# Rework of the overlap between attention tail, token scatter, expert row loading and the ordering of the accumulating output sends

A Trainium2 kernel in raw Bass, reviewed for correctness before it was run.

## The reference

~~~python
import numpy as np
import jax
import jax.numpy as jnp
def _softmax(x, axis=-1):
    return jax.nn.softmax(x, axis=axis)
def _gelu(x):
    return jax.nn.gelu(x, approximate=True)
def _silu(x):
    return jax.nn.silu(x)
def _sigmoid(x):
    return jax.nn.sigmoid(x)
def _layernorm(x, axis=-1, eps=1e-05):
    m = jnp.mean(x, axis=axis, keepdims=True)
    v = jnp.var(x, axis=axis, keepdims=True)
    return (x - m) / jnp.sqrt(v + eps)
def _scatter_add(tgt, idx, src, axis=0):
    return tgt.at[idx].add(src)
def _segment_sum(src, seg, n):
    return jax.ops.segment_sum(src, seg, n)
kernel_name = 'mk_prb_d1_jaxref_r4_f0e1e1'
def setup_inputs(seed: int=0):
    np.random.seed(seed)
    _w = jnp.asarray
    def _L0_attn_setup():
        import jax, jax.numpy as jnp
        import numpy as np
        D_MODEL = 256
        N_HEADS = 16
        D_HEAD = D_MODEL // N_HEADS
        EPS = 1e-05
        @jax.custom_vjp
        def spike(x):
            return (x >= 0).astype(x.dtype)
        def _spike_fwd(x):
            return (spike(x), x)
        def _spike_bwd(x, g):
            return (g / (1.0 + (jnp.pi * x) ** 2),)
        spike.defvjp(_spike_fwd, _spike_bwd)
        def lif(x, v_th):
            return spike(x - v_th)
        def layer_norm(x, g, b):
            mu = jnp.mean(x, axis=-1, keepdims=True)
            var = jnp.mean((x - mu) ** 2, axis=-1, keepdims=True)
            return (x - mu) * jax.lax.rsqrt(var + EPS) * g + b
        def log_pe_bias(n_q, n_k):
            pos_q = jnp.arange(n_q)[:, None]
            pos_k = jnp.arange(n_k)[None, :]
            dist = jnp.abs(pos_q - pos_k).astype(jnp.float32)
            max_len = max(n_q, n_k)
            bias = jnp.ceil(jnp.log2((max_len - 1) / (dist + 1.0)))
            return jnp.maximum(bias, 0.0)
        key = jax.random.key(seed)
        ks = jax.random.split(key, 16)
        D = D_MODEL
        std = 1.0 / np.sqrt(D)
        inp = {'query': jax.random.normal(ks[0], (2, 512, D), dtype=jnp.float32), 'Wq': jax.random.normal(ks[1], (D, D), dtype=jnp.float32) * std, 'bq': jnp.zeros((D,), jnp.float32), 'Wk': jax.random.normal(ks[2], (D, D), dtype=jnp.float32) * std, 'bk': jnp.zeros((D,), jnp.float32), 'Wv': jax.random.normal(ks[3], (D, D), dtype=jnp.float32) * std, 'bv': jnp.zeros((D,), jnp.float32), 'Wo': jax.random.normal(ks[4], (D, D), dtype=jnp.float32) * std, 'bo': jnp.zeros((D,), jnp.float32), 'gq': jnp.ones((D,), jnp.float32), 'betaq': jnp.zeros((D,), jnp.float32), 'gk': jnp.ones((D,), jnp.float32), 'betak': jnp.zeros((D,), jnp.float32), 'gv': jnp.ones((D,), jnp.float32), 'betav': jnp.zeros((D,), jnp.float32), 'go': jnp.ones((D,), jnp.float32), 'betao': jnp.zeros((D,), jnp.float32), 'scale': jnp.asarray(np.sqrt(1.0 / D_HEAD), jnp.float32)}
        return inp
    _L0_attn_in = _L0_attn_setup()
    def _L0_ffn_setup():
        import jax, jax.numpy as jnp
        import numpy as np
        E = 8
        H = 256
        D = 256
        TOP_K = 2
        key = jax.random.key(seed)
        k0, k1, k2, k3 = jax.random.split(key, 4)
        x = jax.random.normal(k0, (1, 512, H), dtype=jnp.float32)
        router_w = jax.random.normal(k1, (E, H), dtype=jnp.float32) * (1.0 / np.sqrt(H))
        up_proj = jax.random.normal(k2, (E, H, 2 * D), dtype=jnp.float32) * (1.0 / np.sqrt(H))
        down_proj = jax.random.normal(k3, (E, D, H), dtype=jnp.float32) * (1.0 / np.sqrt(D))
        return {'x': x, 'router_w': router_w, 'up_proj': up_proj, 'down_proj': down_proj}
    _L0_ffn_in = _L0_ffn_setup()
    _d = {'L0_attn_query': _L0_attn_in['query'], 'L0_attn_Wq': _L0_attn_in['Wq'], 'L0_attn_bq': _L0_attn_in['bq'], 'L0_attn_Wk': _L0_attn_in['Wk'], 'L0_attn_bk': _L0_attn_in['bk'], 'L0_attn_Wv': _L0_attn_in['Wv'], 'L0_attn_bv': _L0_attn_in['bv'], 'L0_attn_Wo': _L0_attn_in['Wo'], 'L0_attn_bo': _L0_attn_in['bo'], 'L0_attn_gq': _L0_attn_in['gq'], 'L0_attn_betaq': _L0_attn_in['betaq'], 'L0_attn_gk': _L0_attn_in['gk'], 'L0_attn_betak': _L0_attn_in['betak'], 'L0_attn_gv': _L0_attn_in['gv'], 'L0_attn_betav': _L0_attn_in['betav'], 'L0_attn_go': _L0_attn_in['go'], 'L0_attn_betao': _L0_attn_in['betao'], 'L0_attn_scale': _L0_attn_in['scale'], 'L0_ffn_router_w': _L0_ffn_in['router_w'], 'L0_ffn_up_proj': _L0_ffn_in['up_proj'], 'L0_ffn_down_proj': _L0_ffn_in['down_proj']}
    _x0 = _d['L0_attn_query']
    _d['L0_attn_query'] = jax.random.normal(jax.random.fold_in(jax.random.key(seed), 1), (2, 2048, 256), dtype=_x0.dtype)
    del _x0
    return _d
def reference(L0_attn_query, L0_attn_Wq, L0_attn_bq, L0_attn_Wk, L0_attn_bk, L0_attn_Wv, L0_attn_bv, L0_attn_Wo, L0_attn_bo, L0_attn_gq, L0_attn_betaq, L0_attn_gk, L0_attn_betak, L0_attn_gv, L0_attn_betav, L0_attn_go, L0_attn_betao, L0_attn_scale, L0_ffn_router_w, L0_ffn_up_proj, L0_ffn_down_proj):
    def _L0_attn_ref(query, Wq, bq, Wk, bk, Wv, bv, Wo, bo, gq, betaq, gk, betak, gv, betav, go, betao, scale):
        import jax, jax.numpy as jnp
        import numpy as np
        D_MODEL = 256
        N_HEADS = 16
        D_HEAD = D_MODEL // N_HEADS
        EPS = 1e-05
        @jax.custom_vjp
        def spike(x):
            return (x >= 0).astype(x.dtype)
        def _spike_fwd(x):
            return (spike(x), x)
        def _spike_bwd(x, g):
            return (g / (1.0 + (jnp.pi * x) ** 2),)
        spike.defvjp(_spike_fwd, _spike_bwd)
        def lif(x, v_th):
            return spike(x - v_th)
        def layer_norm(x, g, b):
            mu = jnp.mean(x, axis=-1, keepdims=True)
            var = jnp.mean((x - mu) ** 2, axis=-1, keepdims=True)
            return (x - mu) * jax.lax.rsqrt(var + EPS) * g + b
        def log_pe_bias(n_q, n_k):
            pos_q = jnp.arange(n_q)[:, None]
            pos_k = jnp.arange(n_k)[None, :]
            dist = jnp.abs(pos_q - pos_k).astype(jnp.float32)
            max_len = max(n_q, n_k)
            bias = jnp.ceil(jnp.log2((max_len - 1) / (dist + 1.0)))
            return jnp.maximum(bias, 0.0)
        B, N, D = query.shape
        H, Dh = (N_HEADS, D_HEAD)
        Q = lif(layer_norm(query @ Wq.T + bq, gq, betaq), 1.0)
        K = lif(layer_norm(query @ Wk.T + bk, gk, betak), 1.0)
        V = lif(layer_norm(query @ Wv.T + bv, gv, betav), 1.0)
        Q = Q.reshape(B, N, H, Dh).transpose(0, 2, 1, 3)
        K = K.reshape(B, N, H, Dh).transpose(0, 2, 1, 3)
        V = V.reshape(B, N, H, Dh).transpose(0, 2, 1, 3)
        qk = jnp.einsum('bhld,bhmd->bhlm', Q, K)
        q_sum = Q.sum(-1, keepdims=True)
        k_sum = K.sum(-1, keepdims=True)
        hamming = q_sum + jnp.swapaxes(k_sum, 2, 3) - 2.0 * qk
        attn = Dh - hamming + log_pe_bias(N, N)[None, None]
        out = jnp.einsum('bhlm,bhmd->bhld', attn * scale, V)
        out = lif(out, 0.5)
        out = out.transpose(0, 2, 1, 3).reshape(B, N, D)
        out = lif(layer_norm(out @ Wo.T + bo, go, betao), 1.0)
        return out
    def _L0_ffn_ref(x, router_w, up_proj, down_proj):
        import jax, jax.numpy as jnp
        import numpy as np
        E = 8
        H = 256
        D = 256
        TOP_K = 2
        B, T, _ = x.shape
        xt = x.reshape(-1, H)
        N = xt.shape[0]
        logits = jnp.einsum('nh,eh->ne', xt, router_w)
        probs = jax.nn.softmax(logits, axis=-1)
        scores, expert_idx = jax.lax.top_k(probs, TOP_K)
        scores = scores / jnp.sum(scores, axis=-1, keepdims=True)
        gate = jnp.zeros((N, E), dtype=xt.dtype).at[jnp.arange(N)[:, None], expert_idx].add(scores)
        h = jnp.einsum('nh,ehd->end', xt, up_proj)
        hidden = jax.nn.silu(h[..., :D]) * h[..., D:]
        out_e = jnp.einsum('end,edh->enh', hidden, down_proj)
        out = jnp.einsum('ne,enh->nh', gate, out_e)
        return out.reshape(B, T, H)
    x = L0_attn_query
    xn = _layernorm(x, axis=-1)
    x = x + _L0_attn_ref(xn, L0_attn_Wq, L0_attn_bq, L0_attn_Wk, L0_attn_bk, L0_attn_Wv, L0_attn_bv, L0_attn_Wo, L0_attn_bo, L0_attn_gq, L0_attn_betaq, L0_attn_gk, L0_attn_betak, L0_attn_gv, L0_attn_betav, L0_attn_go, L0_attn_betao, L0_attn_scale) + _L0_ffn_ref(xn, L0_ffn_router_w, L0_ffn_up_proj, L0_ffn_down_proj)
    return x
_drawn_inputs = setup_inputs
def setup_inputs(seed=0):
    import zlib
    import numpy as np
    out = dict(_drawn_inputs(seed))
    spreads = {'L0_attn_bq': (0.0, 0.1),
     'L0_attn_bk': (0.0, 0.1),
     'L0_attn_bv': (0.0, 0.1),
     'L0_attn_bo': (0.0, 0.1),
     'L0_attn_gq': (1.0, 0.2),
     'L0_attn_betaq': (0.0, 0.1),
     'L0_attn_gk': (1.0, 0.2),
     'L0_attn_betak': (0.0, 0.1),
     'L0_attn_gv': (1.0, 0.2),
     'L0_attn_betav': (0.0, 0.1),
     'L0_attn_go': (1.0, 0.2),
     'L0_attn_betao': (0.0, 0.1)}
    factors = {}
    for name, (base, spread) in spreads.items():
        noise = np.random.default_rng([zlib.crc32(name.encode()), seed]).standard_normal(out[name].shape)
        drawn = base * np.exp(spread * noise) if base else spread * noise
        out[name] = jnp.asarray(drawn.astype(out[name].dtype))
    for name, factor in factors.items():
        out[name] = (out[name] * factor).astype(out[name].dtype)
    return out
~~~

## The kernel before

This version passed the check below.

Parts that the change does not touch are left out, as marked.

~~~python
from contextlib import ExitStack
import numpy as np
import concourse.bass as bass
from concourse import mybir
F32 = mybir.dt.float32
F32R = mybir.dt.float32r
BF16 = mybir.dt.bfloat16
FP16 = mybir.dt.float16
I32 = mybir.dt.int32
ALU = mybir.AluOpType
ACT = mybir.ActivationFunctionType
AXX = mybir.AxisListType.X
P = 128
B, N, D = 2, 2048, 256
HEAD = 16
E, F = 8, 256
NT = B * N // P
NB = N // P
KC = D // P
G3, G4 = 3, 4
TOPK = 2
SLOT_TILES = (B * N * TOPK + E * (P - 1)) // P
QUADS = (SLOT_TILES - 1) // 4
SLOTS = SLOT_TILES * P
PADS = SLOTS - B * N * TOPK
PC = PADS // P
ROW = D + 4
X_CHUNKS = [(0, 4), (4, 8), (8, 16), (16, 24), (24, NT)]
RG = 4
EP = KC + 1
PIECES = E * EP
PW = 2 * F
EPS = 1e-5
BIG = 1.0e38
BELOW_ALL = -3.0e38
OFFSETS = [0, 1, -1, 2, -2, 4, -4, 8, -8]
WARM = 16
POOL_PIECES = 8
LGT_PIECE, BIAS_PIECE, RT_PIECE, XT_PIECE = 9, 13, 15, 17
XT_TILES = NT - RG
LEAD = 3
RING = 4
JUNK = 4
FREED, FREED_MORE = 14, 22
SCATTERED = 26
LATE_PIECES = {6 + 3 * k: POOL_PIECES + k for k in range(6)}
ATTENTION_PIECES = {1 + k: POOL_PIECES + 6 + k for k in range(PIECES - POOL_PIECES - 6)}
FIRST_ROWS = 14
def near_blocks(a):
    return [k for k in OFFSETS if 0 <= a + k < NB]
def spiking_moe(nc, x, w_all, w_first, router, bias, gain, beta, scale, experts, ident, ident_b, toep, far_map, far_pick,
                head_mask, before, route_const, pad_mark, out):
    with ExitStack() as ctx:
        def sem(name):
            return ctx.enter_context(nc.semaphore(name))
        slot_x = nc.dram_tensor("slot_x", (SLOTS, ROW), F32, kind="Internal").ap()
        vec_d = nc.dram_tensor("vec_d", (2, G4 * D), F32, kind="Internal").ap()
# ... lines 58 to 64 left out
        ctx.enter_context(nc.sbuf_tensor("arena", [P, room], F32))
        ends = {}
        def place_in(start):
            at = [start]
            def put(name, shape, dt=F32):
# ... lines 70 to 82 left out
        id_f = keep("id_f", [P, P])
        id_b = keep("id_b", [P, P], BF16)
        ones_r = keep("ones_r", [P, P], F32R)
        half_s = keep("half_s", [P, P], BF16)
        pick_s = keep("pick_s", [P, far_pick.shape[1]], BF16)
        mask_s = keep("mask_s", [P, P], BF16)
        neg_half = keep("neg_half", [P, NT])
        gate = keep("gate", [P, 4])
        half_gate = keep("half_gate", [P, 4])
        landed = keep("landed", [P, SLOT_TILES, 4], I32)
        pad_row = keep("pad_row", [P, ROW])
        last_row = keep("last_row", [P, 4])
        pos = keep("pos", [P, TOPK, NT], I32)
        owner_f = keep("owner_f", [P, SLOT_TILES])
        owner = keep("owner", [P, SLOT_TILES], I32)
        pad_i = keep("pad_i", [P, PC], I32)
        eps_c = keep("eps_c", [P, 1])
        ssq, veps, std, inv_std = (keep(n, [P, 2, 2 * G3]) for n in ("ssq", "veps", "std", "inv_std"))
        rstd = keep("rstd", [P, 2, B])
        junk = keep("junk", [P, JUNK, D], BF16)
# ... lines 103 to 151 left out
        per_e = put("per_e", [P, 8, E])
        per_i = put("per_i", [P, 2, E], I32)
        owner_w = put("owner_w", [P, SLOT_TILES, E])
        pad_w = put("pad_w", [P, PC, E])
        gwork = put("gwork", [P, 4, NT])
        pad_f = put("pad_f", [P, PC])
        rc = put("rc", [P, route_const.shape[1]])
        put = place_in(r_q + 4 * NT * E * 4 + NT * E * 2)
        first_f = put("first_f", [P, SLOT_TILES])
        landed_w = put("landed_w", [P, SLOT_TILES, 4], I32)
        assert (SLOT_TILES * 5 + 32) * 4 <= 3 * E * NT * 4
        r_a = max(ends[r_q], ends[r_v])
        put = place_in(r_a)
        w_h = put("w_h", [P, KC, G3 * D], F32R)
        w0_r = place_in(r_a + KC * G3 * D * 4)("w0_r", [P, G3 * D])
        w_l = put("w_l", [P, KC, G3 * D], F32R)
        r_e = r_a + 2 * KC * G3 * D * 4
        ew_f = put("ew_f", [P, 2, PW])
        ex = place_in(r_e)("ex", [P, 4, ROW])
        assert ends[r_e] >= ends[r_a]
        put = place_in(r_a)
        gact = put("gact", [P, 2, F])
        hid = put("hid", [P, 2, F])
        hidT_h = put("hidT_h", [P, 2, KC, P], F32R)
        hidT_l = put("hidT_l", [P, 2, KC, P], F32R)
        ey = put("ey", [P, 4, D])
        r_b = ends[r_e]
        put = place_in(r_b)
        xT_h = put("xT_h", [P, RING, KC, P], F32R)
        xT_l = put("xT_l", [P, RING, KC, P], F32R)
        qk_spk = put("qk_spk", [P, 4, 2, D], BF16)
        before_s = put("before_s", [P, P], BF16)
        ones_b = put("ones_b", [P, P], BF16)
        put = place_in(r_b)
        exT_h = put("exT_h", [P, 2, KC, P], F32R)
        exT_l = put("exT_l", [P, 2, KC, P], F32R)
        banks = [ctx.enter_context(nc.psum_tensor(f"bank{i}", [P, 512], F32)) for i in range(8)]
        def part(bank, h):
            return banks[bank][:, D * h:D * h + D]
        x_ps = [banks[i] for i in range(4)]
        lgT_ps = [banks[4], banks[5]]
        lg_ps = banks[7]
        rank_ps = banks[7]
        proj_ps = [[part(3 * r + i // 2, i % 2) for i in range(2 * G3)] for r in range(2)]
        q_ps = banks[6][:, 0:P].bitcast(BF16)
        kv_ps = banks[7]
# ... lines 198 to 204 left out
        w_ps = [banks[4], banks[5]]
        def spk(a):
            return qT[:, a * B:(a + 1) * B, :]
        names = """vec_in bias_in const_in router_in ident_in scale_in w_in small_in toep_in
            base_in w_based row0_gone ones_in pool_set ones_set two_set two_out two_back w_summed b_summed w_signed w_halved w_parted wo_parted b_signed b_halved bias_set
            xstat_done xvar_done xrstd_done xn_done xs_ready x_turned xT_ready logitsT logitsT_set routed
            chosen_set ranked gap_set gate_exp gates_set placed pads_placed pads_marked pads_done scattered
            q_turned xh_set xl_set qT_set proj_done ssq_done std_done heron spk_done kv_done
            piece_h piece_l pool_piece far_built far_set half_summed kv_set
            ex_turned exh_set exl_set sends_begun up_done gact_done hid_done hid_turned hidh_set hidl_set down_done ey_done dest_done
            dve_order pool_order w_gone
            s_done o_done o_turned oT_set out_proj w_ssq w_var w_rstd w_spk spk_added scattered_first scattered_more gate_half gate_set landed_set""".split()
        names.append("eps_set")
        s = {n: sem(n) for n in names}
        x_in = [sem(f"x_in{c}") for c in range(len(X_CHUNKS))]
        piece_in = [sem(f"piece_in{i}") for i in range(2)]
        ex_in = [sem(f"ex_in{i}") for i in range(4)]
        y_out = [sem(f"y_out{i}") for i in range(4)]
        x_back = [sem(f"x_back{u}") for u in range(4)]
        out_done = [sem(f"out_done{u}") for u in range(4)]
        def num(i):
            return isinstance(i, int)
        def early(t, n):
            return num(t) and t < n
        def cut(ap2, start, width):
            return ap2[:, start:start + width] if num(start) else ap2[:, bass.ds(start, width)]
        def entry(t, i):
# ... lines 232 to 237 left out
        PAIR = [(0, 0), (0, 1), (0, 2), (1, 2), (1, 0), (1, 1)]
# ... lines 239 to 262 left out
        def _(sp):
            for c, (lo, hi) in enumerate(X_CHUNKS):
                for b in range(B):
                    sp.dma_start(xn[:, lo + b:hi:B, 0:D], x_pairs[:, lo // B:hi // B, b, :]).then_inc(x_in[c], 16)
            sp.wait_ge(s["two_set"], 1)
            sp.dma_start(vec_d.rearrange("i (p j) -> p i j", p=P), two_col[:, :, :]).then_inc(s["two_out"], 16)
            sp.wait_ge(s["two_out"], 16)
            sp.dma_start(thr_r[:, :], vec_d[0].partition_broadcast(P)).then_inc(s["two_back"], 16)
            sp.dma_start(sgn_r[:, :], vec_d[1].partition_broadcast(P)).then_inc(s["two_back"], 16)
            def load_piece(n, u):
                if not early(n, 2):
                    sp.wait_ge(s["pool_piece"], n - 1)
                sp.dma_start(ew_f[:, u, :], entry(pieces, n)).then_inc(piece_in[u], 16)
            loop(sp, POOL_PIECES + 2, 2, lambda n, m: load_piece(n, m % 2), peel=4)
            def load_late(n):
                sp.wait_ge(s["piece_l"], n - 1 - POOL_PIECES)
                sp.dma_start(ew_f[:, n % 2, :], pieces[:, n]).then_inc(piece_in[n % 2], 16)
            for n in range(POOL_PIECES + 2, POOL_PIECES + len(LATE_PIECES)):
                load_late(n)
            sp.wait_ge(s["scattered_first"], 16 * TOPK * FREED)
            sp.dma_start(toep_s[:, :, :], toep).then_inc(s["toep_in"], 16)
            sp.dma_start(far_s[:, :], far_map).then_inc(s["toep_in"], 16)
            def load_tile(j, slot):
                if not early(j, 4):
                    sp.wait_ge(s["ex_turned"], j - 3)
                    sp.wait_ge(s["dest_done"], j - 3)
                    sp.wait_ge(s["gate_set"], j - 3)
                sp.dma_start(ex[:, slot, :], entry(slot_x_tiles, j)).then_inc(ex_in[slot], 16)
            def store_block(a):
                sp.wait_ge(s["spk_added"], a + 1)
                sp.dma_start(out_pairs[:, a], xo[:, a % 4, :, :]).then_inc(out_done[a % 4], 16)
            sp.wait_ge(s["scattered_more"], 16 * TOPK * (FREED_MORE - FREED))
            for a in range(NB):
                if a >= 4:
                    sp.wait_ge(out_done[a % 4], 16 * (a // 4))
                sp.dma_start(xo[:, a % 4, :, :], x_pairs[:, a, :, :]).then_inc(x_back[a % 4], 16)
                if a + 1 in ATTENTION_PIECES:
                    load_late(ATTENTION_PIECES[a + 1])
                if a >= 3:
                    store_block(a - 3)
                if a == FIRST_ROWS:
                    sp.wait_ge(s["scattered"], 16 * TOPK * (NT - FREED_MORE))
                    sp.wait_ge(s["pads_done"], 16 * PC)
                    sp.wait_ge(s["piece_l"], PIECES - POOL_PIECES)
                    for j in range(4):
                        load_tile(j, j)
            for a in range(NB - 3, NB):
                store_block(a)
            for j in range(4, 8):
                load_tile(j, j % 4)
            with sp.Fori(0, QUADS - 2) as i:
                for u in range(4):
                    load_tile(i * 4 + (8 + u), u)
            for j in range(4 * QUADS, SLOT_TILES):
                load_tile(j, j % 4)
            for r in range(4):
                sp.wait_ge(y_out[r], 16 + 16 * len(range(r, SLOT_TILES, 4)))
        @block.scalar
        def _(act):
            act.dma_start(g_col[:, 0, :], gain.rearrange("(p j) -> p j", p=P)).then_inc(s["vec_in"], 16)
            act.dma_start(g_col[:, 1, :], beta.rearrange("(p j) -> p j", p=P)).then_inc(s["vec_in"], 16)
            act.dma_start(id_f[:, :], ident).then_inc(s["ident_in"], 16)
            act.dma_start(w_rt[:, :, :], router.rearrange("(c k) n -> k c n", k=P)).then_inc(s["router_in"], 16)
            act.dma_start(w_f[:, :, :], w_all.rearrange("(c k) n -> k c n", k=P)).then_inc(s["w_in"], 16)
            act.dma_start(w0_r[:, :], w_first.partition_broadcast(P)).then_inc(s["base_in"], 16)
            act.dma_start(bias_f[:, :], bias).then_inc(s["bias_in"], 16)
# ... lines 329 to 359 left out
            def keep_xh(t):
                if t % RG == 0:
                    act.wait_ge(s["ones_in"], t // RG + 1)
                if t >= RING:
                    act.wait_ge(s["proj_done"], G3 * (t - RING + 1))
                nc.scalar.activation(flat2(xT_h[:, t % RING, :, :]), xT_of(t), ACT.Copy).then_inc(s["xh_set"], 1)
            def piece_upper(n):
# ... lines 367 to 409 left out
            def project(t):
                even = t % 2 == 0
                if even:
                    act.wait_ge(s["b_summed"] if t == 0 else s["ssq_done"], 1 if t == 0 else G3 * t)
                act.wait_ge(s["proj_done"], G3 * t + (2 if even else 1))
                squares(t, 0 if even else 2)
                if t >= 4:
# ... lines 417 to 424 left out
                if not even:
                    act.wait_ge(s["proj_done"], G3 * t + 3)
                    squares(t, 4)
                    if t == 1:
# ... lines 429 to 445 left out
            def keep_exh(j, m):
                act.wait_ge(s["ex_turned"], j + 1)
                nc.scalar.activation(flat2(exT_h[:, m % 2, :, :]), ex_ps[m % 2], ACT.Copy).then_inc(s["exh_set"], 1)
            def keep_hidh(j, m):
                act.wait_ge(s["hid_turned"], j + 1)
                nc.scalar.activation(flat2(hidT_h[:, m % 2, :, :]), hT_ps[m % 2], ACT.Copy).then_inc(s["hidh_set"], 1)
            def keep_y(j, m, stored):
                act.wait_ge(s["down_done"], j + 1)
                act.wait_ge(s["gate_set"], j + 1)
                act.wait_ge(y_out[m % 4], 16 * (stored + 1) if num(stored) else stored * 16 + 16)
                nc.scalar.activation(ey[:, m % 4, :], y_ps[m % 2], ACT.Copy, scale=gate[:, m % 4:m % 4 + 1]).then_inc(s["ey_done"], 1)
            def expert(j, m, i):
                gate_act(j, m)
                if not (num(j) and j >= SLOT_TILES - 2):
                    keep_exh(j + 2, m + 2)
                if not early(j, 1):
                    keep_hidh(j - 1, m - 1)
                if not early(j, 2):
                    keep_y(j - 2, m - 2, i - 1 if m % 4 < 2 else i)
            def keep_oT(a):
                act.wait_ge(s["o_turned"], a + 1)
                if a >= 2:
                    act.wait_ge(s["out_proj"], B * (a - 1))
                nc.scalar.activation(oT[:, a % 2, :, :].rearrange("p c k -> p (c k)"), o_ps[a % 2], ACT.Copy).then_inc(s["oT_set"], 1)
            def out_squares(a):
                if a >= 2:
                    act.wait_ge(s["w_var"], a - 1)
                if a == 0:
                    act.wait_ge(s["ssq_done"], G3 * NT)
                else:
                    act.wait_ge(s["w_ssq"], B * a)
                act.wait_ge(s["out_proj"], B * (a + 1))
                for b in range(B):
                    nc.scalar.activation(junk[:, b, :], w_ps[a % 2][:, b * D:(b + 1) * D], ACT.Square,
                                         accum_out=ssq[:, a % 2, b:b + 1]).then_inc(s["w_ssq"], 1)
            for t in (NT - 4, NT - 3, NT - 2):
                keep_qT(t, t)
# ... lines 483 to 509 left out
        def _(pool):
# ... lines 511 to 515 left out
            def settled():
                pool.wait_ge(s["pool_order"], order[0])
            step(g.memset(neg_half[:, :], -0.5))
            g.memset(ones_b[:, :], 1.0).then_inc(s["ones_set"], 1)
# ... lines 520 to 527 left out
            settled()
            pool.dma_start(pad_row[:, D:ROW], pad_mark[:, 0:4]).then_inc(s["pads_marked"], 16)
            pool.dma_start(last_row[:, :], pad_mark[:, 4:8]).then_inc(s["pads_marked"], 16)
            def first_rstd(c):
                pool.wait_ge(s["xvar_done"], c + 1)
                cols = slice(*X_CHUNKS[c])
                g.tensor_tensor(xrstd[:, cols], xvar[:, cols], neg_half[:, cols], ALU.pow).then_inc(s["xrstd_done"], 1)
            def piece_lower(n, m):
                pool.wait_ge(s["piece_h"], n + 1)
                g.tensor_tensor(piece(n, 1), ew_f[:, m % 2, :], piece(n, 0).bitcast(F32), ALU.subtract).then_inc(s["pool_piece"], 1)
            def subtract_base(c):
                g.tensor_tensor(w_f[:, c, 0:G3 * D], w_f[:, c, 0:G3 * D], w0_r[:, :], ALU.subtract).then_inc(s["w_based"], 1)
            def set_ones(group):
                pool.wait_ge(s["logitsT"], group + 1)
                n = RG if (group + 1) * RG <= XT_TILES else RG // 2
                for t in range(0, RG, n):
# ... lines 544 to 547 left out
            first_rstd(1)
            pool.wait_ge(s["w_in"], 16)
            pool.wait_ge(s["base_in"], 16)
            subtract_base(1)
            pool.wait_ge(s["w_based"], 1)
            g.memset(w0_r[0:1, :], 0.0).then_inc(s["row0_gone"], 1)
            pool.wait_ge(s["row0_gone"], 1)
            subtract_base(0)
            for c in range(2, len(X_CHUNKS) - 1):
# ... lines 557 to 559 left out
            for n in range(1, POOL_PIECES):
                if n < 4:
                    set_ones(n - 1)
                if n == 4:
                    for group in range(3, NT // RG):
                        set_ones(group)
                    pool.wait_ge(s["w_halved"], 2 * KC)
                    g.tensor_tensor(wo_l[:, :, :], w_f[:, :, G3 * D:], wo_h[:, :, :].bitcast(F32), ALU.subtract).then_inc(s["wo_parted"], 1)
                piece_lower(n, n)
            def scatter(t):
                done = "scattered_first" if t < FREED else "scattered_more" if t < FREED_MORE else "scattered"
                for k in range(TOPK):
                    pool.indirect_dma_start(slot_x, bass.IndirectOffsetOnAxis(ap=pos[:, k, t:t + 1], axis=0),
                                            xn[:, t, :], None).then_inc(s[done], 16)
            def scatter_pad(c):
                pool.indirect_dma_start(slot_x, bass.IndirectOffsetOnAxis(ap=pad_i[:, c:c + 1], axis=0),
                                        pad_row[:, :], None).then_inc(s["pads_done"], 16)
            pool.wait_ge(s["placed"], 1)
            pool.wait_ge(s["gates_set"], 1)
            for t in range(SCATTERED):
                pool.wait_ge(s["proj_done"], G3 * (t + LEAD))
                scatter(t)
            def out_rstd(a):
                pool.wait_ge(s["w_var"], a + 1)
                if a >= 2:
                    pool.wait_ge(s["w_spk"], B * (a - 1))
                g.tensor_tensor(rstd[:, a % 2, 0:B], veps[:, a % 2, 0:B], neg_half[:, 0:B], ALU.pow).then_inc(s["w_rstd"], 1)
            for a in range(NB):
                out_rstd(a)
                if a < NT - SCATTERED:
                    scatter(SCATTERED + a)
                elif a == NT - SCATTERED:
                    pool.wait_ge(s["pads_placed"], 1)
                    pool.wait_ge(s["pads_marked"], 32)
                if 0 <= a - (NT - SCATTERED) < PC:
                    scatter_pad(a - (NT - SCATTERED))
            for u in range(4):
                pool.dma_start(out[B * N + u * P:B * N + (u + 1) * P, :], pad_row[:, 0:D]).then_inc(y_out[u], 16)
            pool.wait_ge(s["landed_set"], 1)
            def landings_before(j, n):
                _, counts = nc.values_load_multi_w_load_instructions(
                    landed[0:1, j:j + n, :].rearrange("p j r -> p (j r)"), engines=[mybir.EngineType.Pool],
                    min_val=16, max_val=16 * (SLOT_TILES // 4 + 2))
                return counts
            def send(j, counts):
                pool.wait_ge(s["dest_done"], j + 1)
                pool.wait_ge(s["ey_done"], j + 1)
                for r in range(4):
                    pool.wait_ge(y_out[r], counts[r])
                pool.indirect_dma_start(out, bass.IndirectOffsetOnAxis(ap=dest[:, j:j + 1], axis=0),
                                        ey[:, j % 4, :], None, compute_op=ALU.add).then_inc(y_out[j % 4], 16)
            for u in range(4):
                pool.wait_ge(out_done[u], 16 * NB // 4)
            for j in range(SLOT_TILES):
                if j % 4 == 0:
                    n = min(4, SLOT_TILES - j)
                    counts = landings_before(j, n)
                send(j, counts[j % 4 * 4:j % 4 * 4 + 4])
        @block.vector
        def _(dve):
            v = nc.vector
            order = [0]
            def step(ins):
                order[0] += 1
                return ins.then_inc(s["dve_order"], 1)
            def settled():
                dve.wait_ge(s["dve_order"], order[0])
# ... lines 627 to 669 left out
            def keep_xl(t):
                dve.wait_ge(s["xh_set"], t + 1)
                if t >= RING:
                    dve.wait_ge(s["proj_done"], G3 * (t - RING + 1))
                v.tensor_tensor(flat2(xT_l[:, t % RING, :, :]), xT_of(t), flat2(xT_h[:, t % RING, :, :]).bitcast(F32),
                                ALU.subtract).then_inc(s["xl_set"], 1)
# ... lines 676 to 691 left out
            v.scalar_tensor_tensor(bias_r[0:2, :], bias_h[:, :].bitcast(F32), second_row[:, 1:2], bias_f[:, :],
                                   ALU.mult, ALU.add).then_inc(s["bias_set"], 1)
            for c in range(KC):
                dve.wait_ge(s["w_halved"], 2 * (c + 1))
                v.tensor_tensor(w_l[:, c, :], w_f[:, c, 0:G3 * D], w_h[:, c, :].bitcast(F32), ALU.subtract).then_inc(s["w_parted"], 1)
            keep_xl(1)
            dve.wait_ge(s["const_in"], 32)
            at = 0
            consts = []
            for width in (E, E * NT, SLOT_TILES, PC, NT):
                consts.append(rc[:, at:at + width])
                at += width
            rev, keep_run, tile_start, pad_no, y_place = consts
            step(v.tensor_copy(xn[:, :, D], y_place))
            all_te = [P, NT, E]
            rev_te = rev.unsqueeze(1).broadcast_to(all_te)
            def over_e(col):
                return col.unsqueeze(2).broadcast_to(all_te)
            dve.wait_ge(s["routed"], 1)
            lg = lg_ps[:, 0:NT * E].rearrange("p (t e) -> p t e", e=E)
            def pick(logits, top, low, onehot):
                step(v.tensor_reduce(top, logits, axis=AXX, op=ALU.max))
# ... lines 714 to 772 left out
            def rest_of_routing():
# ... lines 774 to 790 left out
                settled()
                v.tensor_copy(pad_i[:, :], pad_f[:, :]).then_inc(s["pads_placed"], 1)
            def landings():
                all_se = [P, SLOT_TILES, E]
                step(v.tensor_tensor(owner_w[:, :, :], tile_start.unsqueeze(2).broadcast_to(all_se),
                                     starts.unsqueeze(1).broadcast_to(all_se), ALU.is_ge))
                settled()
                step(v.tensor_tensor(owner_w[:, :, :], owner_w[:, :, :], starts.unsqueeze(1).broadcast_to(all_se), ALU.mult))
                settled()
                step(v.tensor_reduce(first_f[:, :], owner_w[:, :, :], axis=AXX, op=ALU.max))
                settled()
                for r in range(4):
                    step(v.tensor_scalar(landed_w[:, :, r], first_f[:, :], float(P * (7 - r)), None, ALU.add))
                settled()
                v.tensor_scalar(landed[:, :, :], landed_w[:, :, :], 9, 4, ALU.logical_shift_right,
                                ALU.logical_shift_left).then_inc(s["landed_set"], 1)
            def keep_exl(j, m):
                dve.wait_ge(s["exh_set"], j + 1)
                v.tensor_tensor(flat2(exT_l[:, m % 2, :, :]), ex_ps[m % 2], flat2(exT_h[:, m % 2, :, :]).bitcast(F32),
                                ALU.subtract).then_inc(s["exl_set"], 1)
            heads = mask_s[:, :].unsqueeze(1).broadcast_to([P, B * KC, P])
            def piece_lower(n, m):
                dve.wait_ge(s["piece_h"], n + 1)
                v.tensor_tensor(piece(n, 1), ew_f[:, m % 2, :], piece(n, 0).bitcast(F32), ALU.subtract).then_inc(s["piece_l"], 1)
            def deviations(pair):
                r = pair % 2
# ... lines 817 to 859 left out
            def keep_hidl(j, m):
                dve.wait_ge(s["hidh_set"], j + 1)
                v.tensor_tensor(flat2(hidT_l[:, m % 2, :, :]), hT_ps[m % 2], flat2(hidT_h[:, m % 2, :, :]).bitcast(F32),
                                ALU.subtract).then_inc(s["hidl_set"], 1)
            def row_places(j, m, loaded):
                u = m % 4
                dve.wait_ge(ex_in[u], 16 * loaded)
                if not early(j, 4):
                    dve.wait_ge(s["ey_done"], j - 3)
                v.scalar_tensor_tensor(half_gate[:, u:u + 1], ex[:, u, D + 1:D + 2], cut(owner_f, j, 1), ex[:, u, D + 2:D + 3],
                                       ALU.is_equal, ALU.mult).then_inc(s["gate_half"], 1)
                v.tensor_scalar(cut(dest, j, 1), ex[:, u, D:D + 1], last_row[:, u:u + 1], None, ALU.min).then_inc(s["dest_done"], 1)
                dve.wait_ge(s["gate_half"], j + 1)
                v.tensor_tensor(gate[:, u:u + 1], half_gate[:, u:u + 1], ex[:, u, D + 3:ROW], ALU.add).then_inc(s["gate_set"], 1)
            def expert(j, m, i):
                hidden(j, m)
                if not (num(j) and j >= SLOT_TILES - 2):
                    keep_exl(j + 2, m + 2)
                row_places(j, m, i + 1)
                if not early(j, 1):
                    keep_hidl(j - 1, m - 1)
            def out_spike(a):
                dve.wait_ge(s["s_done"], a + 1)
                if a >= 2:
                    dve.wait_ge(s["o_turned"], a - 1)
                v.tensor_scalar(o_spk[:, a % 2, :], s_ps[a % 2][:, :], scale_c[:, 0:1], 0.5, ALU.mult, ALU.is_ge).then_inc(s["o_done"], 1)
            def out_variance(a):
                dve.wait_ge(s["w_ssq"], B * (a + 1))
                v.tensor_scalar(veps[:, a % 2, 0:B], ssq[:, a % 2, 0:B], 1.0 / D, EPS, ALU.mult, ALU.add).then_inc(s["w_var"], 1)
            def spike_out(a):
                dve.wait_ge(s["w_rstd"], a + 1)
                for b in range(B):
                    v.scalar_tensor_tensor(spk(a)[:, b, :], w_ps[a % 2][:, b * D:(b + 1) * D], rstd[:, a % 2, b:b + 1],
                                           thr_r[:, G3 * D:], ALU.mult, ALU.is_ge).then_inc(s["w_spk"], 1)
            def add_x(a):
                dve.wait_ge(x_back[a % 4], 16 * (a // 4 + 1))
                dve.wait_ge(s["w_spk"], B * (a + 1))
                both = xo[:, a % 4, :, :]
                v.tensor_tensor(both, both, spk(a), ALU.add).then_inc(s["spk_added"], 1)
            deviations(NT // 2 - 1)
            spikes(NT // 2 - 1, 0, 6)
            dve.wait_ge(s["half_summed"], 1)
            dve.wait_ge(s["scattered_first"], 16 * TOPK * FREED)
            v.tensor_tensor(kv[:, :, :], kv_ps[:, :].rearrange("p (g k) -> p g k", k=P), heads, ALU.mult).then_inc(s["kv_set"], 1)
            dve.wait_ge(s["scale_in"], 16)
            for a in range(NB):
                out_spike(a)
                if a >= 2:
                    out_variance(a - 2)
                if a >= 3:
                    add_x(a - 3)
                if a in ATTENTION_PIECES:
                    piece_lower(ATTENTION_PIECES[a], ATTENTION_PIECES[a])
                if a >= 2:
                    spike_out(a - 2)
            for j in range(2):
                keep_exl(j, j)
            out_variance(NB - 2)
            add_x(NB - 3)
            spike_out(NB - 2)
            hidden(0, 0)
            keep_exl(2, 2)
            row_places(0, 0, 1)
            out_variance(NB - 1)
            add_x(NB - 2)
            spike_out(NB - 1)
            for j in range(1, 4):
                expert(j, j, 0)
                if j == 1:
                    add_x(NB - 1)
            with dve.Fori(1, QUADS) as i:
                for u in range(4):
# ... lines 932 to 936 left out
        def _(pe):
# ... lines 938 to 994 left out
            def project(t):
                r = t // 2 % 2
                pe.wait_ge(s["xl_set"], t + 1)
                for i in range(t % 2 * G3, (t % 2 + 1) * G3):
# ... lines 999 to 1002 left out
                    for c in range(KC):
                        last = three(proj_ps[r][i], xT_h[:, t % RING, c, :], xT_l[:, t % RING, c, :], w_h[:, c, cols], w_l[:, c, cols],
                                     c == 0, c == KC - 1)
                    last.then_inc(s["proj_done"], 1)
            def sum_kv(t, m):
                for c in range(KC):
# ... lines 1009 to 1048 left out
            def turn_hid(j, m):
                u = m % 2
                if num(j) and j < 2:
                    pe.wait_ge(s["w_spk"], B * (NB - 1 + j))
                pe.wait_ge(s["hid_done"], j + 1)
                for c in range(KC):
# ... lines 1055 to 1077 left out
            def near_sum(a):
                if a >= 2:
                    pe.wait_ge(s["o_done"], a - 1)
                for n, k in enumerate(near_blocks(a)):
                    mm(s_ps[a % 2][:, :], toep_s[:, OFFSETS.index(k), :], v_spk[:, (a + k) * B * D:(a + k + 1) * B * D],
                       start=(n == 0), stop=False, skip_group_check=True)
            def rest_of_sum(a):
# ... lines 1085 to 1088 left out
                for b in range(B):
                    for c in range(KC):
                        g = b * KC + c
                        last = mm(dst[:, g * P:(g + 1) * P], qT[:, a * B + b, c * P:(c + 1) * P], kv[:, g, :],
                                  start=False, stop=(g == B * KC - 1), skip_group_check=True)
                last.then_inc(s["s_done"], 1)
            def turn_o(a):
                pe.wait_ge(s["o_done"], a + 1)
                if a == 0:
                    pe.wait_ge(s["qT_set"], NT)
                if a >= 2:
                    pe.wait_ge(s["oT_set"], a - 1)
                for g in range(B * KC):
                    last = turn(o_ps[a % 2][:, g * P:(g + 1) * P], o_spk[:, a % 2, g * P:(g + 1) * P], id_b[:, :])
                last.then_inc(s["o_turned"], 1)
            def project_out(a):
                pe.wait_ge(s["oT_set"], a + 1)
                if a >= 2:
                    pe.wait_ge(s["w_spk"], B * (a - 1))
                for b in range(B):
                    dst = w_ps[a % 2][:, b * D:(b + 1) * D]
                    mm(dst, ones_r[:, :], bias_r[:, :], start=True, stop=False)
                    for c in range(KC):
                        mm(dst, oT[:, a % 2, b * KC + c, :], wo_h[:, c, :], start=False, stop=False)
                        last = mm(dst, oT[:, a % 2, b * KC + c, :], wo_l[:, c, :], start=False, stop=(c == KC - 1))
                    last.then_inc(s["out_proj"], 1)
            pe.wait_ge(s["pads_placed"], 1)
            w4 = experts_of(0, 4)
            turn_q(NT - 4, NT - 4)
# ... lines 1118 to 1132 left out
            pe.wait_ge(s["far_set"], 1)
            mm(kv_ps[:, :], half_s[:, :], far_v[:, :], start=False, stop=True, skip_group_check=True).then_inc(s["half_summed"], 1)
            for a in range(NB):
                if a >= 2:
# ... lines 1137 to 1145 left out
            project_out(NB - 2)
            pe.wait_ge(s["pool_piece"], POOL_PIECES)
            pe.wait_ge(s["piece_l"], PIECES - POOL_PIECES)
            up_proj(0, 0, w4[0])
            turn_ex(2, 2, 1)
# ... lines 1151 to 1187 left out
def kernel(**inputs):
# ... lines 1189 to 1195 left out
    no = np.arange(P)
    tile_no = np.arange(NT)
    first_token = (tile_no % B) * N + tile_no // B * P
    route_const = np.concatenate([
        np.broadcast_to(E - np.arange(E), (P, E)),
        np.broadcast_to(np.arange(E * NT) % NT > 0, (P, E * NT)),
        np.broadcast_to(np.arange(SLOT_TILES) * P, (P, SLOT_TILES)),
        np.arange(PC)[None, :] * P + no[:, None],
        first_token[None, :] + no[:, None],
    ], axis=1).astype(np.float32)
    pad_mark = np.stack([np.full(P, TOPK * B * N), np.full(P, -1), np.zeros(P), np.zeros(P), *(B * N + u * P + no for u in range(4))], axis=1)
    up = w("ffn_up_proj").reshape(E, KC, P, PW)
    down = w("ffn_down_proj").reshape(E, KC, P, D).transpose(0, 2, 1, 3).reshape(E, 1, P, KC * D)
    w_all = np.concatenate([w("attn_W" + n).T for n in "qkvo"], axis=1)
    w_first = w_all[0, 0:G3 * D].copy()
    w_all[0, 0:G3 * D] = np.concatenate([w("attn_b" + n) for n in "qkv"])
    arrays = {
        "x": w("attn_query"),
        "w_all": w_all,
# ... lines 1215 to 1233 left out
    args = [nc.dram_tensor(n, a.shape, mybir.dt.from_np(a.dtype), kind="ExternalInput").ap() for n, a in arrays.items()]
    args.append(nc.dram_tensor("out", (B * N + 4 * P, D), F32, kind="ExternalOutput").ap())
# ... lines 1236 to 1238 left out
~~~

## The change

The change shortens the hand-over from attention to experts. The Pool engine issues every token scatter and pad scatter before the attention loop, then takes over the residual add for the first 14 blocks. Expert row tiles get a buffer that no longer shares space with the weight staging buffer, so they can be loaded and their gates computed while attention still runs. The per-tile landing table shrinks from four counts to one, and only the first tile of an expert really waits for the earlier sends.

~~~diff
--- before.py
+++ after.py
@@ -41,12 +41,12 @@
 LEAD = 3
 RING = 4
 JUNK = 4
 FREED, FREED_MORE = 14, 22
-SCATTERED = 26
 LATE_PIECES = {6 + 3 * k: POOL_PIECES + k for k in range(6)}
-ATTENTION_PIECES = {1 + k: POOL_PIECES + 6 + k for k in range(PIECES - POOL_PIECES - 6)}
-FIRST_ROWS = 14
+ATTENTION_PIECES = {k: POOL_PIECES + 6 + k for k in range(PIECES - POOL_PIECES - 6)}
+FIRST_ROWS = 9
+POOL_SUMS = NB - 2
 def near_blocks(a):
     return [k for k in OFFSETS if 0 <= a + k < NB]
 def spiking_moe(nc, x, w_all, w_first, router, bias, gain, beta, scale, experts, ident, ident_b, toep, far_map, far_pick,
                 head_mask, before, route_const, pad_mark, out):
@@ -88,9 +88,9 @@
         mask_s = keep("mask_s", [P, P], BF16)
         neg_half = keep("neg_half", [P, NT])
         gate = keep("gate", [P, 4])
         half_gate = keep("half_gate", [P, 4])
-        landed = keep("landed", [P, SLOT_TILES, 4], I32)
+        landed = keep("landed", [P, SLOT_TILES], I32)
         pad_row = keep("pad_row", [P, ROW])
         last_row = keep("last_row", [P, 4])
         pos = keep("pos", [P, TOPK, NT], I32)
         owner_f = keep("owner_f", [P, SLOT_TILES])
@@ -157,26 +157,22 @@
         pad_f = put("pad_f", [P, PC])
         rc = put("rc", [P, route_const.shape[1]])
         put = place_in(r_q + 4 * NT * E * 4 + NT * E * 2)
         first_f = put("first_f", [P, SLOT_TILES])
-        landed_w = put("landed_w", [P, SLOT_TILES, 4], I32)
-        assert (SLOT_TILES * 5 + 32) * 4 <= 3 * E * NT * 4
+        assert SLOT_TILES <= 3 * E * NT
         r_a = max(ends[r_q], ends[r_v])
         put = place_in(r_a)
         w_h = put("w_h", [P, KC, G3 * D], F32R)
         w0_r = place_in(r_a + KC * G3 * D * 4)("w0_r", [P, G3 * D])
         w_l = put("w_l", [P, KC, G3 * D], F32R)
-        r_e = r_a + 2 * KC * G3 * D * 4
         ew_f = put("ew_f", [P, 2, PW])
-        ex = place_in(r_e)("ex", [P, 4, ROW])
-        assert ends[r_e] >= ends[r_a]
         put = place_in(r_a)
         gact = put("gact", [P, 2, F])
         hid = put("hid", [P, 2, F])
         hidT_h = put("hidT_h", [P, 2, KC, P], F32R)
         hidT_l = put("hidT_l", [P, 2, KC, P], F32R)
         ey = put("ey", [P, 4, D])
-        r_b = ends[r_e]
+        r_b = ends[r_a]
         put = place_in(r_b)
         xT_h = put("xT_h", [P, RING, KC, P], F32R)
         xT_l = put("xT_l", [P, RING, KC, P], F32R)
         qk_spk = put("qk_spk", [P, 4, 2, D], BF16)
@@ -184,8 +180,9 @@
         ones_b = put("ones_b", [P, P], BF16)
         put = place_in(r_b)
         exT_h = put("exT_h", [P, 2, KC, P], F32R)
         exT_l = put("exT_l", [P, 2, KC, P], F32R)
+        ex = put("ex", [P, 4, ROW])
         banks = [ctx.enter_context(nc.psum_tensor(f"bank{i}", [P, 512], F32)) for i in range(8)]
         def part(bank, h):
             return banks[bank][:, D * h:D * h + D]
         x_ps = [banks[i] for i in range(4)]
@@ -212,9 +209,9 @@
             q_turned xh_set xl_set qT_set proj_done ssq_done std_done heron spk_done kv_done
             piece_h piece_l pool_piece far_built far_set half_summed kv_set
             ex_turned exh_set exl_set sends_begun up_done gact_done hid_done hid_turned hidh_set hidl_set down_done ey_done dest_done
             dve_order pool_order w_gone
-            s_done o_done o_turned oT_set out_proj w_ssq w_var w_rstd w_spk spk_added scattered_first scattered_more gate_half gate_set landed_set""".split()
+            s_done o_done o_turned oT_set out_proj w_ssq w_var w_rstd w_spk pool_added spk_added scattered_first scattered_more gate_half gate_set landed_set""".split()
         names.append("eps_set")
         s = {n: sem(n) for n in names}
         x_in = [sem(f"x_in{c}") for c in range(len(X_CHUNKS))]
         piece_in = [sem(f"piece_in{i}") for i in range(2)]
@@ -288,36 +285,42 @@
                     sp.wait_ge(s["dest_done"], j - 3)
                     sp.wait_ge(s["gate_set"], j - 3)
                 sp.dma_start(ex[:, slot, :], entry(slot_x_tiles, j)).then_inc(ex_in[slot], 16)
             def store_block(a):
-                sp.wait_ge(s["spk_added"], a + 1)
+                if a < POOL_SUMS:
+                    sp.wait_ge(s["pool_added"], a + 1)
+                else:
+                    sp.wait_ge(s["spk_added"], a - POOL_SUMS + 1)
                 sp.dma_start(out_pairs[:, a], xo[:, a % 4, :, :]).then_inc(out_done[a % 4], 16)
             sp.wait_ge(s["scattered_more"], 16 * TOPK * (FREED_MORE - FREED))
             for a in range(NB):
                 if a >= 4:
                     sp.wait_ge(out_done[a % 4], 16 * (a // 4))
                 sp.dma_start(xo[:, a % 4, :, :], x_pairs[:, a, :, :]).then_inc(x_back[a % 4], 16)
-                if a + 1 in ATTENTION_PIECES:
-                    load_late(ATTENTION_PIECES[a + 1])
+                if a in ATTENTION_PIECES:
+                    load_late(ATTENTION_PIECES[a])
                 if a >= 3:
                     store_block(a - 3)
                 if a == FIRST_ROWS:
+                    sp.wait_ge(s["half_summed"], 1)
                     sp.wait_ge(s["scattered"], 16 * TOPK * (NT - FREED_MORE))
                     sp.wait_ge(s["pads_done"], 16 * PC)
-                    sp.wait_ge(s["piece_l"], PIECES - POOL_PIECES)
                     for j in range(4):
                         load_tile(j, j)
-            for a in range(NB - 3, NB):
-                store_block(a)
-            for j in range(4, 8):
-                load_tile(j, j % 4)
+            load_tile(4, 0)
+            load_tile(5, 1)
+            store_block(NB - 3)
+            load_tile(6, 2)
+            store_block(NB - 2)
+            load_tile(7, 3)
+            store_block(NB - 1)
             with sp.Fori(0, QUADS - 2) as i:
                 for u in range(4):
                     load_tile(i * 4 + (8 + u), u)
             for j in range(4 * QUADS, SLOT_TILES):
                 load_tile(j, j % 4)
             for r in range(4):
-                sp.wait_ge(y_out[r], 16 + 16 * len(range(r, SLOT_TILES, 4)))
+                sp.wait_ge(y_out[r], 32 + 16 * len(range(r, SLOT_TILES, 4)))
         @block.scalar
         def _(act):
             act.dma_start(g_col[:, 0, :], gain.rearrange("(p j) -> p j", p=P)).then_inc(s["vec_in"], 16)
             act.dma_start(g_col[:, 1, :], beta.rearrange("(p j) -> p j", p=P)).then_inc(s["vec_in"], 16)
@@ -451,9 +454,9 @@
                 nc.scalar.activation(flat2(hidT_h[:, m % 2, :, :]), hT_ps[m % 2], ACT.Copy).then_inc(s["hidh_set"], 1)
             def keep_y(j, m, stored):
                 act.wait_ge(s["down_done"], j + 1)
                 act.wait_ge(s["gate_set"], j + 1)
-                act.wait_ge(y_out[m % 4], 16 * (stored + 1) if num(stored) else stored * 16 + 16)
+                act.wait_ge(y_out[m % 4], 16 * (stored + 2) if num(stored) else stored * 16 + 32)
                 nc.scalar.activation(ey[:, m % 4, :], y_ps[m % 2], ACT.Copy, scale=gate[:, m % 4:m % 4 + 1]).then_inc(s["ey_done"], 1)
             def expert(j, m, i):
                 gate_act(j, m)
                 if not (num(j) and j >= SLOT_TILES - 2):
@@ -575,47 +578,58 @@
                 pool.indirect_dma_start(slot_x, bass.IndirectOffsetOnAxis(ap=pad_i[:, c:c + 1], axis=0),
                                         pad_row[:, :], None).then_inc(s["pads_done"], 16)
             pool.wait_ge(s["placed"], 1)
             pool.wait_ge(s["gates_set"], 1)
-            for t in range(SCATTERED):
-                pool.wait_ge(s["proj_done"], G3 * (t + LEAD))
+            for t in range(NT):
+                pool.wait_ge(s["proj_done"], G3 * min(t + LEAD, NT - 2))
                 scatter(t)
+            pool.wait_ge(s["pads_placed"], 1)
+            pool.wait_ge(s["pads_marked"], 32)
+            for c in range(PC):
+                scatter_pad(c)
             def out_rstd(a):
                 pool.wait_ge(s["w_var"], a + 1)
                 if a >= 2:
                     pool.wait_ge(s["w_spk"], B * (a - 1))
                 g.tensor_tensor(rstd[:, a % 2, 0:B], veps[:, a % 2, 0:B], neg_half[:, 0:B], ALU.pow).then_inc(s["w_rstd"], 1)
+            def add_block(a):
+                pool.wait_ge(x_back[a % 4], 16 * (a // 4 + 1))
+                pool.wait_ge(s["w_spk"], B * (a + 1))
+                both = xo[:, a % 4, :, :]
+                g.tensor_tensor(both, both, spk(a), ALU.add).then_inc(s["pool_added"], 1)
             for a in range(NB):
                 out_rstd(a)
-                if a < NT - SCATTERED:
-                    scatter(SCATTERED + a)
-                elif a == NT - SCATTERED:
-                    pool.wait_ge(s["pads_placed"], 1)
-                    pool.wait_ge(s["pads_marked"], 32)
-                if 0 <= a - (NT - SCATTERED) < PC:
-                    scatter_pad(a - (NT - SCATTERED))
+                if 1 <= a <= POOL_SUMS:
+                    add_block(a - 1)
             for u in range(4):
-                pool.dma_start(out[B * N + u * P:B * N + (u + 1) * P, :], pad_row[:, 0:D]).then_inc(y_out[u], 16)
+                for half in range(2):
+                    rows = B * N + u * P + half * (P // 2)
+                    pool.dma_start(out[rows:rows + P // 2, :], pad_row[0:P // 2, 0:D]).then_inc(y_out[u], 16)
             pool.wait_ge(s["landed_set"], 1)
+            later = [pool.alloc_register(f"later{u}") for u in range(4)]
             def landings_before(j, n):
                 _, counts = nc.values_load_multi_w_load_instructions(
-                    landed[0:1, j:j + n, :].rearrange("p j r -> p (j r)"), engines=[mybir.EngineType.Pool],
+                    landed[0:1, j:j + n], engines=[mybir.EngineType.Pool],
                     min_val=16, max_val=16 * (SLOT_TILES // 4 + 2))
+                for u in range(1, n):
+                    pool.reg_add(later[u], pool.to_reg(counts[u]), 16)
                 return counts
-            def send(j, counts):
+            def send(j, count, count_later):
                 pool.wait_ge(s["dest_done"], j + 1)
                 pool.wait_ge(s["ey_done"], j + 1)
-                for r in range(4):
-                    pool.wait_ge(y_out[r], counts[r])
+                for r in range(j % 4, 4):
+                    pool.wait_ge(y_out[r], count)
+                for r in range(j % 4):
+                    pool.wait_ge(y_out[r], count_later)
                 pool.indirect_dma_start(out, bass.IndirectOffsetOnAxis(ap=dest[:, j:j + 1], axis=0),
                                         ey[:, j % 4, :], None, compute_op=ALU.add).then_inc(y_out[j % 4], 16)
             for u in range(4):
                 pool.wait_ge(out_done[u], 16 * NB // 4)
             for j in range(SLOT_TILES):
                 if j % 4 == 0:
                     n = min(4, SLOT_TILES - j)
                     counts = landings_before(j, n)
-                send(j, counts[j % 4 * 4:j % 4 * 4 + 4])
+                send(j, counts[j % 4], later[j % 4])
         @block.vector
         def _(dve):
             v = nc.vector
             order = [0]
@@ -697,12 +711,12 @@
             keep_xl(1)
             dve.wait_ge(s["const_in"], 32)
             at = 0
             consts = []
-            for width in (E, E * NT, SLOT_TILES, PC, NT):
+            for width in (E, E * NT, SLOT_TILES, PC, NT, SLOT_TILES):
                 consts.append(rc[:, at:at + width])
                 at += width
-            rev, keep_run, tile_start, pad_no, y_place = consts
+            rev, keep_run, tile_start, pad_no, y_place, rounds = consts
             step(v.tensor_copy(xn[:, :, D], y_place))
             all_te = [P, NT, E]
             rev_te = rev.unsqueeze(1).broadcast_to(all_te)
             def over_e(col):
@@ -798,13 +812,13 @@
                 step(v.tensor_tensor(owner_w[:, :, :], owner_w[:, :, :], starts.unsqueeze(1).broadcast_to(all_se), ALU.mult))
                 settled()
                 step(v.tensor_reduce(first_f[:, :], owner_w[:, :, :], axis=AXX, op=ALU.max))
                 settled()
-                for r in range(4):
-                    step(v.tensor_scalar(landed_w[:, :, r], first_f[:, :], float(P * (7 - r)), None, ALU.add))
-                settled()
-                v.tensor_scalar(landed[:, :, :], landed_w[:, :, :], 9, 4, ALU.logical_shift_right,
-                                ALU.logical_shift_left).then_inc(s["landed_set"], 1)
+                step(v.tensor_tensor(first_f[:, :], first_f[:, :], tile_start, ALU.is_equal))
+                settled()
+                step(v.tensor_tensor(first_f[:, :], first_f[:, :], rounds, ALU.mult))
+                settled()
+                v.tensor_scalar(landed[:, :], first_f[:, :], 16.0, None, ALU.add).then_inc(s["landed_set"], 1)
             def keep_exl(j, m):
                 dve.wait_ge(s["exh_set"], j + 1)
                 v.tensor_tensor(flat2(exT_l[:, m % 2, :, :]), ex_ps[m % 2], flat2(exT_h[:, m % 2, :, :]).bitcast(F32),
                                 ALU.subtract).then_inc(s["exl_set"], 1)
@@ -874,9 +888,10 @@
             def expert(j, m, i):
                 hidden(j, m)
                 if not (num(j) and j >= SLOT_TILES - 2):
                     keep_exl(j + 2, m + 2)
-                row_places(j, m, i + 1)
+                if not early(j, 4):
+                    row_places(j, m, i + 1)
                 if not early(j, 1):
                     keep_hidl(j - 1, m - 1)
             def out_spike(a):
                 dve.wait_ge(s["s_done"], a + 1)
@@ -905,22 +920,20 @@
             for a in range(NB):
                 out_spike(a)
                 if a >= 2:
                     out_variance(a - 2)
-                if a >= 3:
-                    add_x(a - 3)
-                if a in ATTENTION_PIECES:
-                    piece_lower(ATTENTION_PIECES[a], ATTENTION_PIECES[a])
+                if a - 1 in ATTENTION_PIECES:
+                    piece_lower(ATTENTION_PIECES[a - 1], ATTENTION_PIECES[a - 1])
                 if a >= 2:
                     spike_out(a - 2)
+                if a >= NB - 4:
+                    row_places(a - (NB - 4), a - (NB - 4), 1)
             for j in range(2):
                 keep_exl(j, j)
             out_variance(NB - 2)
-            add_x(NB - 3)
             spike_out(NB - 2)
             hidden(0, 0)
             keep_exl(2, 2)
-            row_places(0, 0, 1)
             out_variance(NB - 1)
             add_x(NB - 2)
             spike_out(NB - 1)
             for j in range(1, 4):
@@ -1201,8 +1214,9 @@
         np.broadcast_to(np.arange(E * NT) % NT > 0, (P, E * NT)),
         np.broadcast_to(np.arange(SLOT_TILES) * P, (P, SLOT_TILES)),
         np.arange(PC)[None, :] * P + no[:, None],
         first_token[None, :] + no[:, None],
+        np.broadcast_to(16 * (np.arange(SLOT_TILES) // 4 + 1), (P, SLOT_TILES)),
     ], axis=1).astype(np.float32)
     pad_mark = np.stack([np.full(P, TOPK * B * N), np.full(P, -1), np.zeros(P), np.zeros(P), *(B * N + u * P + no for u in range(4))], axis=1)
     up = w("ffn_up_proj").reshape(E, KC, P, PW)
     down = w("ffn_down_proj").reshape(E, KC, P, D).transpose(0, 2, 1, 3).reshape(E, 1, P, KC * D)
~~~

## The check

The check is the build for the chip, then a run in the instruction-level simulator with its race detector on. The run must end, and the outputs must be finite and agree with the reference within bounds. The ways it can end:

A. it passes
B. a data race: two accesses to the same memory (SBUF, PSUM or DRAM) that nothing orders, a PSUM bank conflict among them
C. a semaphore race: a wait that different increments can meet, or an increment or clear that is not ordered with a wait and can change what the wait sees
D. deadlock or hang: instructions wait on each other for ever, whether the build finds the cycle, the simulator stops, or the run times out
E. NaN or inf turns up in an output or on the way
F. wrong values: finite, but they differ from the reference by more than the check allows
G. a read of memory that was never written or still holds another tile's data, or an access out of bounds
H. the build refuses the kernel: no space, an operand or instruction that the hardware rules do not allow, or a check of the builder such as low-precision accumulation
I. the chip stops the program with an error

## The review, before the run

Constants: `NT`=32, `NB`=16, `SLOT_TILES`=71, `QUADS`=17, `PC`=7.

**Landing counts.** `y_out[u]` now starts at 32, from two half-row DMAs of 16.
- The first tile j of an expert gets 16 + 16·(j//4+1).
- Lanes r ≥ j%4 hold j//4 earlier tiles, so the full value is 32+16·(j//4), which equals `count`. Lanes r < j%4 hold one more, which is `count_later`.
- Tile 0 has `first_f`=0=`tile_start`, so it waits for 32 on all four lanes. That covers both zeroing halves.
- Other tiles wait for 16 or 32, already met. Pool order places them after their expert's first tile. Rows within an expert are distinct.
- Trailing pad tiles share dump rows only within a lane. `keep_y` orders those through `16 * (stored + 2)`.
- The maximum is 16·19=304, equal to `max_val`. SP's final wait, `32 + 16 * len(...)`, matches.

**Wait at 16.** Two unordered DMAs feed the same semaphore, so a bare wait at 16 would be ambiguous. Pool has already waited for 32 on every lane at tile 0, so both increments precede any such wait.

**Registers.** `later[u]` is rewritten for each quad, in Pool order, before its waits. `later[0]` is never used. The last quad has n=3 and needs only `later[1]` and `later[2]`. A raw register passed to `wait_ge` is the unusual API use here.

**`ex` placement.** `exT_h` and `exT_l` take 4096 bytes from `r_b`. `ex` covers 4096..8256, which is `xT_l` plus 64 bytes of `qk_spk` slot 0.
- SP waits for `half_summed`. PE reaches it after all projections and after `turn_q(NT - 4, NT - 4)`, the last transpose reading that slot. DVE's writes precede those reads.
- `ew_f` is no longer aliased, so dropping the `piece_l` wait is sound.
- `r_b = ends[r_a]` relies on `ends` keeping a maximum over both layouts (16384 against 12288 bytes). That code is not shown, but `r_a = max(ends[r_q], ends[r_v])` over shared regions suggests it.

**Scatter counts.** 28, 16 and 20 DMAs give 448, 256 and 320, as awaited. The largest `proj_done` wait is 90 of 96 and needs nothing from attention. `pads_marked` still precedes the pad scatters, and `pads_done` still precedes tile loads, so `last_row` is ordered before `row_places`.

**Residual add.** `add_block(a)` waits for `x_back` and for `w_spk` ≥ 2(a+1). The store waits for `pool_added`, and the reload waits for `out_done`. Blocks 14 and 15 wait for `spk_added` 1 and 2. Pool adds 14 blocks, DVE two.

**Deadlock.**
- ACT step a presumably now needs the piece SP loads at iteration a. SP must first store block a−4, which needs Pool's add after `out_rstd(a-3)`. That needs DVE step a−1 and ACT's `out_squares(a-3)`. If ACT follows the DVE and PE stagger, that was at ACT step a−1. One step of slack remains; the ACT loop is not shown.
- DVE first needs `ex` at a=12. SP loads it at iteration 9, after `store_block(6)`, which needs DVE only up to a=9.
- At the tail, `load_tile(7, 3)` before `store_block(NB - 1)` waits for `ex_turned` 4. That depends on no send, because `keep_y(0..3)` needs only the initial 32.

**Row places.** Tiles 0–3 run once in the attention loop, and `expert` skips them with `early(j, 4)`. The `gate_half`, `dest_done` and `gate_set` counts stay in order. `load_tile(4..7)` waits for them before overwriting `ex`. `dest` is now written earlier; its placement is not shown.

**Constants and numerics.** The six widths match the concatenation order. All landing values are exact in fp32 and converted to int32. The `landed` table saves 852 bytes against 284 more in `rc`. Adding 0/1 spikes on GpSimd keeps the same fp32 result.

**Least trusted:** the ACT–SP–Pool–DVE ring in the attention loop, then the 16-count wait on the doubly fed `y_out`.

A 0.76, B 0.07, C 0.05, D 0.05, E 0.005, F 0.02, G 0.015, H 0.025, I 0.005.

Forecast: A

## The result

The version passed the check. It also gave the right result on a Trainium2 chip.

## Which parts matter

Each of these was run through the same check:

- the change without its part at lines 292 to 319 (from `sp.wait_ge(s["spk_added"], a + 1)`) of the kernel before: deadlocked ("DeadlockException: Deadlock detected! / simulate(): machine quiescent with 10 timeline(s) still parked — deadlock: /   core 0 I-1510: parked on SemWait { wait: SyncWait { sync_type: semaphore, id: 186, ant_name: Some("w_var"), wait_mode: sem_ge_imm, wait_value: Some(1), wait_reg: None }, receive_overhead_ns: 35 }")

## Why

**Late pieces.** `ATTENTION_PIECES` now has keys 0 to 9 for pieces 14 to 23.
- SP loads key a at its iteration a (`if a in ATTENTION_PIECES`). DVE uses it one step later (`piece_lower(ATTENTION_PIECES[a - 1], ...)`).
- `load_late` for key a waits for `piece_l` ≥ a+5. That is the six late pieces plus keys 0 to a−2, all finished by DVE step a−1.
- At iteration a SP also needs block a−4 stored. The add of that block follows `out_rstd(a-3)`, which needs `out_variance(a-3)`, also at DVE step a−1.
- Neither condition needs the piece being loaded, so these waits point backwards.

**The run without SP's part.** It restores `if a + 1 in ATTENTION_PIECES`, which starts at key 1, so no line loads piece 14.
- In DVE's code, `piece_lower` for key 0 stands at step 1, before `out_variance(0)` at step 2. It waits for `piece_h` ≥ 15, ACT's conversion of piece 14.
- In Pool's code, `out_rstd(0)` opens the attention loop and waits for `w_var` ≥ 1, which only `out_variance(0)` gives. The one parked wait printed is `w_var` with value 1; ACT's `out_squares(2)` waits for the same count, and the message names no engine.
- SP at iteration 1 would ask for piece 16 and wait for `piece_l` ≥ 7, which also needs piece 14.

The restored `spk_added` wait would stall too. SP's `store_block(0)` at iteration 3 would wait for a count that DVE now first raises after its loop, in `add_x(NB - 2)`. That stall comes too late to leave `w_var` short of 1. Alone it was not run.

**Rows loaded at iteration 9.** Pool issues all scatters and pad scatters before its attention loop, so `pads_done` ≥ 112 needs no attention step. Left in the old loop, the last pad scatter would stand in Pool trip 12. Trip 11 holds `add_block(10)`, which needs the x load of SP iteration 10, and SP would be waiting for the pads at iteration 9. That would be a cycle (not run).

**`ex` in its new place.** It covers bytes 4096 to 8256 from `r_b`: all of `xT_l` and 64 bytes of `qk_spk`. `sp.wait_ge(s["half_summed"], 1)` comes before the first load. PE raises it after the projections and after `turn_q(NT - 4, NT - 4)` in code order. `ex` no longer shares bytes with `ew_f`, so the `piece_l` wait could go. SP's `store_block(6)`, just before, already waits on `pool_added` ≥ 7, which follows DVE's own wait for `half_summed`, so SP's wait makes explicit an order that this chain also gives (its removal was not run).

**Landing counts.** Each lane starts at 32 from two zeroing DMAs of 64 rows each.
- An expert's first tile j waits for 32 + 16·(j//4) on lanes from j%4 up, and 16 more on lower lanes. These are exactly the sends before it.
- Other tiles wait for 16 or 32, already met when Pool passed tile 0. Rows of one expert are distinct, so its sends may overlap.
- Dump rows repeat only within a lane. `keep_y` waits for the earlier send of that lane through `16 * (stored + 2)`.
- With one zeroing DMA of 16 per lane, tile 0 would wait for 32 for ever (not run).

**Residual adds.** Pool's 14 additions raise `pool_added`. DVE's two raise `spk_added` to 1 and 2. `store_block` splits at `POOL_SUMS` accordingly.

**Not settled.** The run removed the whole of SP's part, so it does not isolate a line. ACT's attention loop and `piece_upper` are not shown; that ACT stops on piece 14 is inferred. The landing table, the `half_summed` wait and the scatter order have no run of their own.

## On a chip

A simulator pass leaves open the real completion order of overlapping DMAs, which matters wherever accumulating sends reach the same bytes: the Trainium skill's page "DMA: Bandwidth & Descriptors" says that nothing holds the bytes between an accumulate's read and its write, and that another DMA's write landing in between is lost. Here the chip also gave the right result, but the outcome shown does not establish every timing.

## The review in hindsight

The forecast was right. The deciding steps were the counts. The deadlock section followed block a−4 through `out_rstd(a-3)` to DVE step a−1, and found that the loads at iteration 9 need DVE "only up to a=9". The landing section showed that, for an expert's first tile, `count` and `count_later` equal the initial 32 plus the sends already issued on each lane.

Its first choice for least trust, "the ACT–SP–Pool–DVE ring in the attention loop", is where the run without SP's part deadlocked.

One real gap: the review said that ACT step a "presumably now needs the piece SP loads at iteration a" and did not count the keys. Keys 0 to 9 against SP's iterations show that every piece from 14 to 23 is loaded exactly once. The same count shows that the old `a + 1` test would skip piece 14. It also gave a data race more chance than a deadlock, although its own first doubt was about engines waiting on each other.

## What to carry to other kernels

When a change shifts the keys of a schedule that several engines read, list which trip of each engine produces and uses every key, the first and last included. A single key nobody loads can stop the whole ring, and the wait reported may be several engines away from the missing load. When work moves to another engine, check that every wait now names the semaphore that the new engine raises. For sends that accumulate in DRAM, check that each send to a repeated row waits for the full completion count of the earlier one, as the Trainium skill's DMA page asks.
